# A change to a kernel

A Trainium2 kernel in raw Bass. Each change is traced through the code before it is run; then its result is given, and at the end why.

## The inputs

From the reference program:

~~~python
kernel_name = 'mk_flamingo_gated_d1_seqx_r4_27bb30'
~~~

The reference program's inputs, by name, type and shape:

~~~text
x: float32 [16, 256, 256]
ctx_1024: float32 [16, 256, 256]
g_xattn: float32 [1]
g_ffn: float32 [1]
L0_xattn_wq: float32 [256, 256]
L0_xattn_wk: float32 [256, 256]
L0_xattn_wv: float32 [256, 256]
L0_xattn_wo: float32 [256, 256]
L0_ffn_wi: float32 [1024, 256]
L0_ffn_bi: float32 [1024]
L0_ffn_wo: float32 [256, 1024]
L0_ffn_bo: float32 [256]
L0_ffn_lora_A: float32 [8, 16, 256]
L0_ffn_lora_B: float32 [8, 1024, 16]
L0_ffn_gate_w: float32 [8, 256]
L0_ffn_gate_b: float32 [8]
~~~

## The kernel

This version passes the check below. Parts that the changes do not touch are left out, as marked.

~~~python
from contextlib import ExitStack
import numpy as np
import concourse.bass as bass
from concourse import mybir
F32 = mybir.dt.float32
F32R = mybir.dt.float32r
BF16 = mybir.dt.bfloat16
I32 = mybir.dt.int32
ALU = mybir.AluOpType
ACT = mybir.ActivationFunctionType
AX = mybir.AxisListType
P = 128
BATCH, SEQ, D = 16, 256, 256
HEADS, HD = 16, 16
FF, EXPERTS, RANK = 1024, 8, 16
EPS = 1e-5
GB = 2
GT = GB * SEQ
GROUPS = BATCH // GB
TT = GT // P
DK = D // P
QUADS = HEADS // 4
HSLOT = 32
CHUNKS = FF // P
NAG = EXPERTS * RANK + EXPERTS
SPLITS = 3
SROWS = SPLITS * HD
HALF = 8
SCALE = 1.0 / float(np.sqrt(HD))
MASKED = -1e30
RSQRT_MAGIC = 0x5F3759DF
def plan(fills):
    count, where = {}, {}
    for name, bank in fills:
        where[name] = (bank, count.get(bank, 0))
        count[bank] = count.get(bank, 0) + 1
    return where, count
HEAD = [("k", 0), ("k", 1), ("xT", 0), ("xT", 1), ("q", 0), ("q", 1)]
VALUES = [("v", 0), ("v", 1)]
SCORES = []
for _b in range(GB):
    SCORES += [("S", _b, _q, _p) for _q in range(QUADS) for _p in range(3)] + [("mT", _b)]
PROBS = []
for _u in range(GB * QUADS + 1):
    if _u < GB * QUADS:
        PROBS += [("ST", _u // QUADS, _u % QUADS, _p) for _p in range(3)]
    if _u > 0:
        _v = _u - 1
        PROBS += [("AV", _v // QUADS, _v % QUADS)]
        if _v % 2:
            PROBS += [("raw", _v // QUADS, (_v % QUADS) // 2)]
    if _u == QUADS + 1:
        PROBS += [("oT", 0), ("oT", 1)]
    if _u == QUADS + 2:
        PROBS += [("nT", 0)]
TAIL = [("oT", 2), ("oT", 3), ("nT", 1)]
FFN = []
for _c in range(CHUNKS + 3):
    if _c < CHUNKS:
        FFN.append(("up1", _c))
    if 0 <= _c - 1 < CHUNKS:
        FFN.append(("up2", _c - 1))
    if 0 <= _c - 2 < CHUNKS:
        FFN.append(("split", _c - 2))
    if 0 <= _c - 3 < CHUNKS:
        FFN.append(("down", _c - 3))
FFN += [("out", 0), ("out", 1)]
MID = [("wo", 0), ("wo", 1), ("ln2",), ("x2T", 0), ("x2T", 1), ("ag", 0), ("ag", 1), ("route",), ("aT", 0), ("aT", 1)]
M_FILLS, M_COUNT = plan([(("wo", 0), 4), (("wo", 1), 5), (("x2T", 0), 6), (("x2T", 1), 7), (("ag", 0), 4),
                         (("ag", 1), 5), (("aT", 0), 6), (("aT", 1), 7)]
                        + [f for c in range(CHUNKS) for f in ((("up1", c), 4 + c % 2), (("up2", c), 4 + c % 2))]
                        + [(("down", 0), 6), (("down", 1), 7)])
def merge(a, b):
    out, i, j = [], 0, 0
    while i < len(a) or j < len(b):
        if j >= len(b) or (i < len(a) and i * len(b) <= j * len(a)):
            out.append(a[i])
            i += 1
        else:
            out.append(b[j])
            j += 1
    return out
def after(steps, at, more):
    n = steps.index(at) + 1
    return steps[:n] + more + steps[n:]
START = HEAD
_middle = merge(SCORES[10:] + PROBS, FFN[:-4])
_middle = after(_middle, ("ST", 0, 0, 2), [("next ln1",)])
_middle = after(_middle, ("ST", 0, 2, 2), [("next cx",)])
_middle = after(_middle, ("up1", CHUNKS - 1), HEAD[2:4])
_middle = after(_middle, ("AV", 1, 0), HEAD[0:2])
_middle = after(_middle, ("AV", 1, 1), HEAD[4:5])
_middle = after(_middle, ("AV", 1, 2), HEAD[5:6])
BOTH = ([("wo", 0), ("wo", 1)] + VALUES + [("ln2",)] + SCORES[:3] + [("x2T", 0), ("x2T", 1)] + SCORES[3:5]
        + [("ag", 0), ("ag", 1)] + SCORES[5:7] + [("route",)] + SCORES[7:10] + [("aT", 0), ("aT", 1)]
        + _middle + TAIL[:2] + FFN[-4:-3] + TAIL[2:] + FFN[-3:])
M_STEPS = MID + FFN
BOTH_LAST = [s for s in BOTH if s not in HEAD and s[0][:4] != "next"]
ATTENTION = [s for s in BOTH if s not in M_STEPS]
ATTENTION_0 = ATTENTION
for _n in range(3):
    ATTENTION_0 = after(ATTENTION_0, ("ST", 0, _n, 2), [("late weight", _n)])
LAST = M_STEPS
NO_FILL = ("raw", "next ln1", "next cx")
PRE_FILLS, PRE_COUNT = plan([(s, n % 3) for n, s in enumerate(START)])
_rot = [s for s in ATTENTION if s[0] not in NO_FILL + ("AV",)]
A_FILLS, A_COUNT = plan([(s, n % 3) for n, s in enumerate(_rot)]
                        + [(("AV", b, pair), 3) for b in range(GB) for pair in range(QUADS // 2)])
LAST_A_FILLS, _ = plan([(s, A_FILLS[s][0]) for s in ATTENTION if s in A_FILLS and s not in HEAD])
M_KINDS = {s[0] for s in MID + FFN}
NEWTON = 3
LN_LINKS = 5 + 4 * NEWTON
ROUTE_LINKS = 17
A_LINKS = LN_LINKS + TT
M_LINKS = LN_LINKS + ROUTE_LINKS
STACK_DMAS = 2 * DK
class Chain:
    def __init__(self, eng, sem, per):
        self.eng, self.sem, self.per, self.n, self.group = eng, sem, per, 0, 0
    def start(self, group):
        self.group, self.n = group, 0
    def link(self, ins):
        self.n += 1
        ins.then_inc(self.sem, 1)
        self.eng.wait_ge(self.sem, self.group * self.per + self.n)
def flamingo_layer(nc, x, ctxT, g_xattn, g_ffn, wqT, wkT, wvT, woT, wiT, bi, w2T, bo, abT, bT, gate_b, out):
    with ExitStack() as ctx:
        def sb(name, shape, dt):
            return ctx.enter_context(nc.sbuf_tensor(name, shape, dt))
        def sem(name):
            return ctx.enter_context(nc.semaphore(name))
        bank = [ctx.enter_context(nc.psum_tensor(f"bank{i}", [P, 512], F32)) for i in range(8)]
        def pair(name, n, cols):
            return sb(name + "_hi", [P, n, cols], F32R), sb(name + "_lo", [P, n, cols], F32R)
        wq, wk, wv = pair("wq", DK, D), pair("wk", DK, D), pair("wv", DK, D)
        wo = pair("wo", DK, D)
        ab_flat = sb("ab_flat", [P, 2 * DK * NAG + D - NAG], F32R)
        ab = [ab_flat[:, i * DK * NAG:(i + 1) * DK * NAG].rearrange("p (n c) -> p n c", n=DK) for i in range(2)]
        wb = pair("wb", 1, FF)
        wi = pair("wi", DK, FF)
        w2 = pair("w2", CHUNKS, D)
        bi_sb = sb("bi_sb", [P, CHUNKS], F32)
# ... lines 143 to 148 left out
        ident_b = sb("ident_b", [P, P], BF16)
        causal = sb("causal", [P, 1, P], BF16)
        xin = sb("xin", [P, TT, D], F32)
        cin = sb("cin", [P, DK, GT], F32)
        c_hi, c_lo = pair("c", DK, GT)
        xn = sb("xn", [P, TT, D], F32)
        xT_hi, xT_lo = pair("xT", DK, GT)
# ... lines 156 to 229 left out
        held = sem("held")
        def fill(step):
            where, count = (M_FILLS, M_COUNT) if step[0] in M_KINDS else (A_FILLS, A_COUNT)
            b, n = where[step]
            return b, n, count[b]
        def fills_until(step, g):
            if g is START:
                return PRE_FILLS[step][1] + 1
            b, n, per = fill(step)
            if isinstance(g, int) and g == GROUPS - 1 and step in LAST_A_FILLS:
                n = LAST_A_FILLS[step][1]
            return g * per + n + 1 + (0 if step[0] in M_KINDS else PRE_COUNT.get(b, 0))
        def bank_of(step, g):
            return PRE_FILLS[step][0] if g is START else fill(step)[0]
        def wait_full(eng, step, g):
            eng.wait_ge(full[bank_of(step, g)], fills_until(step, g))
        def wait_taken(eng, step, g):
            eng.wait_ge(taken[bank_of(step, g)], fills_until(step, g))
        def wait_free(eng, step, g, first):
            n = fills_until(step, g) - 1
            if not first or n > 0:
                eng.wait_ge(taken[bank_of(step, g)], n)
        def wait_earlier(eng, s, g, per, n, first):
            if not first or n > 0:
                eng.wait_ge(s, g * per + n)
        def hold(eng):
            eng.sem_inc(held, 1)
# ... lines 257 to 270 left out
        NW = len(first_weights)
        weights = first_weights + late_weights
        NSMALL = 5
# ... lines 274 to 276 left out
        heads_dram = nc.dram_tensor("heads_dram", (2, DK, HALF, 2, HD, GT), F32, kind="Internal").ap()
        block = ctx.enter_context(nc.Block())
        @block.sync
        def _(sp):
            def load_group(g):
                sp.wait_ge(xn1_ready, g)
                sp.wait_ge(c_lo_ready, g)
                hold(sp)
                sp.dma_start(xin[:], x_rows[g]).then_inc(x_loaded, 16)
                sp.dma_start(cin[:], c_cols[g]).then_inc(c_loaded, 16)
            def spill(kind, m, g):
                wait_taken(sp, (kind, m), g)
                for part in range(2):
                    sp.dma_start(heads_dram[int(kind == "k"), m, :, part],
                                 compact[:, m, part, :].bitcast(F32)).then_inc((q_spilled, k_spilled)[kind == "k"][m], 16)
            def stack(kind, g, dst, pair_at, single, single_at, s):
                for m in range(DK):
                    sp.wait_ge((q_spilled, k_spilled)[kind == "k"][m], (g + 1) * 32)
                    heads = heads_dram[int(kind == "k"), m].rearrange("h s d t -> (s d) h t")
                    for at_, part in ((pair_at, heads), (single_at, heads[HD * single:HD * (single + 1)])):
                        rows = 64 * m + at_
                        sp.dma_start(dst[rows:rows + part.shape[0], :, :].bitcast(F32), part).then_inc(s, 16)
            def stack_heads(g):
                stack("k", g, k_stack, 0, 0, 2 * HD, k_stacked)
                stack("q", g, q_stack, HD, 0, 0, q_stacked)
            def stack_max(g, b):
                wait_taken(sp, ("mT", b), g)
                for qt in range(2):
                    for m in range(DK):
                        row, head = 64 * m + SROWS, qt * HEADS + m * HALF
                        sp.dma_start(q_stack[row:row + 1, :, b * SEQ + qt * P:b * SEQ + (qt + 1) * P].bitcast(F32),
                                     max_row[head:head + HALF, b, :].bitcast(F32)).then_inc(max_stacked[b], 16)
            def store(f):
                for p in range(2):
                    sp.wait_ge(out_ready, f * 2 + p + 1)
                    hold(sp)
                    sp.dma_start(out_rows[f][:, 2 * p:2 * p + 2, :], fin[:, 2 * p:2 * p + 2, :]).then_inc(out_stored, 16)
            def load_residual(g, has_next):
                wait_full(sp, ("xT", 1), g) if has_next else wait_full(sp, ("x2T", 1), g - 1)
                hold(sp)
                sp.dma_start(xn[:], x_rows[g]).then_inc(res_loaded, 16)
            def group(g, first=False, load_next=True, has_next=True):
                for b in range(GB):
                    stack_max(g, b)
                if load_next:
                    load_group(g + 2)
                load_residual(g, has_next)
                if has_next:
                    for kind, m in (("k", 0), ("k", 1), ("q", 0), ("q", 1)):
                        spill(kind, m, g)
                    wait_full(sp, ("ST", GB - 1, QUADS - 1, 2), g)
                    hold(sp)
                    stack_heads(g + 1)
                if not first:
                    store(g - 1)
            def load_weight(n):
                src, _, stage = weights[n]
                sp.dma_start(stage, src).then_inc(w_loaded[n], 16)
            load_weight(0)
            sp.dma_start(cin[:], c_cols[0]).then_inc(c_loaded, 16)
            sp.dma_start(xin[:], x_rows[0]).then_inc(x_loaded, 16)
            for n in range(1, NW):
                load_weight(n)
            sp.dma_start(gates[:, 0:1], g_xattn.rearrange("(a b) -> a b", a=1).partition_broadcast(P)).then_inc(small_loaded, 16)
            sp.dma_start(gates[:, 1:2], g_ffn.rearrange("(a b) -> a b", a=1).partition_broadcast(P)).then_inc(small_loaded, 16)
            sp.dma_start(bi_sb[:], bi).then_inc(small_loaded, 16)
            sp.dma_start(bo2[:], bo.rearrange("(a b) -> a b", a=1).partition_broadcast(P)).then_inc(small_loaded, 16)
            sp.dma_start(gb_sb[:], gate_b.rearrange("(a b) -> a b", a=1).partition_broadcast(P)).then_inc(small_loaded, 16)
            sp.wait_ge(consts, 3)
            for kind, m in (("k", 0), ("k", 1), ("q", 0), ("q", 1)):
                spill(kind, m, START)
            stack_heads(0)
            load_group(1)
            for n in range(NW, len(weights)):
                load_weight(n)
            group(0, first=True)
            with sp.Fori(1, GROUPS - 2) as g:
                group(g)
            group(GROUPS - 2, load_next=False)
            group(GROUPS - 1, load_next=False, has_next=False)
            store(GROUPS - 1)
            sp.wait_ge(out_stored, 32 * GROUPS)
        @block.tensor
        def _(pe):
            def mm(*a, **k):
                return nc.tensor.matmul(*a, **k)
            def products(dst, lhs, rhs, tiles, more=False):
                todo = [(i, a, b) for i in range(tiles) for a, b in ((0, 0), (0, 1), (1, 0))]
                for n, (i, a, b) in enumerate(todo):
                    last = mm(dst, lhs[a](i), rhs[b](i), start=(n == 0 and not more), stop=(n == len(todo) - 1),
                              skip_group_check=more)
                return last
            def cols(pair_, lo, n):
                return [lambda i, t=t: t[:, i, lo:lo + n] for t in pair_]
            def step(s, g, f, first, first_f):
                kind = s[0]
                if kind in ("next cx", "next ln1", "ln2", "route", "split", "raw", "out"):
                    return
                if kind not in ("AV", "down"):
                    wait_free(pe, s, f if kind in M_KINDS else g, first_f if kind in M_KINDS else first)
                    ps = bank[bank_of(s, f if kind in M_KINDS else g)]
                of = 0 if g is START else g + 1
                if kind == "xT":
                    if s[1] == 0:
                        pe.wait_ge(xn1_ready, of + 1)
                    for t in range(TT):
                        last = nc.tensor.transpose(ps[:, t * P:(t + 1) * P], xn[:, t, s[1] * P:(s[1] + 1) * P], ident[:])
                elif kind == "q":
                    if s[1] == 0:
                        wait_taken(pe, ("xT", 0), g)
                        wait_taken(pe, ("xT", 1), g)
                    last = products(ps[:], cols(wq, s[1] * P, P), cols((xT_hi, xT_lo), 0, GT), DK)
                elif kind == "k":
                    if s[1] == 0:
                        pe.wait_ge(c_hi_ready, of + 1)
                        pe.wait_ge(c_lo_ready, of + 1)
                    last = products(ps[:], cols(wk, s[1] * P, P), cols((c_hi, c_lo), 0, GT), DK)
                elif kind == "v":
                    for i in range(2):
                        last = products(ps[:, i * D:(i + 1) * D], cols((c_hi, c_lo), (2 * s[1] + i) * P, P), cols(wv, 0, D), DK)
                elif kind == "S":
                    _, b, quad, part = s
                    if (b, quad, part) == (0, 0, 0):
                        pe.wait_ge(q_stacked, (g + 1) * 16 * STACK_DMAS)
                        pe.wait_ge(k_stacked, (g + 1) * 16 * STACK_DMAS)
                    rows = slice(64 * (quad // 2), 64 * (quad // 2) + SROWS)
                    heads = range(4) if part == 0 else range(2 * part - 2, 2 * part)
                    width = P if part == 0 else SEQ
                    q0 = b * SEQ + (0 if part == 0 else P)
                    for n, j in enumerate(heads):
                        h = 4 * (quad % 2) + j
                        mm(ps[:, n * width:(n + 1) * width], q_stack[rows, h, q0:q0 + P],
                           k_stack[rows, h, b * SEQ:b * SEQ + width], start=(n == 0), stop=False, skip_group_check=True)
                    edge = ps[:].rearrange("p (n w) -> p n w", w=width)[:, :, width - P:width]
                    last = mm(edge, ident_b[:], causal[:].to_broadcast([P, len(heads), P]), start=False, stop=True, skip_group_check=True)
                elif kind == "mT":
                    wait_taken(pe, ("S", s[1], QUADS - 1, 2), g)
                    last = nc.tensor.transpose(ps[0:2 * HEADS, 0:P], neg_max[:, s[1]].rearrange("p a h -> p (a h)"), ident[:])
                elif kind == "ST":
                    _, b, quad, part = s
                    if (quad, part) == (0, 0):
# ... lines 418 to 426 left out
                elif kind == "AV":
# ... lines 428 to 431 left out
                    if quad % 2 == 0:
                        wait_free(pe, ("AV", b, quad // 2), g, first)
                    c0 = (quad % 2) * SEQ
                    for kt in range(2):
                        for j in range(4):
                            src = probs[:, u % 2, j // 2, (j % 2) * SEQ:(j % 2 + 1) * SEQ] if kt == 0 else \
                                probs[:, u % 2, 2, j * P:(j + 1) * P]
                            last = mm(ps[HSLOT * j:HSLOT * (j + 1), c0 + kt * P:c0 + SEQ],
                                      v_ones[:, 2 * b + kt, 4 * quad + j, :], src,
                                      start=(kt == 0), stop=(kt == 1), skip_group_check=True)
                    last.then_inc(full[3] if quad % 2 else av_done, 1)
                    return
                elif kind == "oT":
                    t = s[1]
                    wait_taken(pe, ("AV", t // 2, 1), g)
                    for quad in range(QUADS):
                        last = nc.tensor.transpose(ps[:, quad * P:(quad + 1) * P], raw[:, quad, t * P:(t + 1) * P], ident[:])
                elif kind == "nT":
                    b = s[1]
                    wait_taken(pe, ("oT", 2 * b + 1), g)
                    for m in range(DK):
                        for i in range(2):
                            last = nc.tensor.transpose(ps[:, m * SEQ + i * P:m * SEQ + (i + 1) * P],
                                                       att[:, 2 * b + i, m * HALF:(m + 1) * HALF, :].rearrange("p h d -> p (h d)"), ident[:])
                elif kind == "wo":
                    if s[1] == 0:
                        wait_taken(pe, ("nT", 0), f)
                        wait_taken(pe, ("nT", 1), f)
                    for i in range(2):
                        last = products(ps[:, i * D:(i + 1) * D], cols((att_hi, att_lo), (2 * s[1] + i) * P, P),
                                        cols(wo, 0, D), DK)
                elif kind == "x2T":
                    if s[1] == 0:
                        pe.wait_ge(xn2_ready, f + 1)
                    for t in range(TT):
                        last = nc.tensor.transpose(ps[:, t * P:(t + 1) * P], xn[:, t, s[1] * P:(s[1] + 1) * P], ident[:])
                elif kind == "ag":
                    if s[1] == 0:
                        wait_taken(pe, ("x2T", 0), f)
                        wait_taken(pe, ("x2T", 1), f)
                    for i in range(2):
                        last = products(ps[:, i * D:(i + 1) * D], cols((xT_hi, xT_lo), (2 * s[1] + i) * P, P),
                                        [lambda j, part=part: ab_flat[:, (part * DK + j) * NAG:(part * DK + j) * NAG + D] for part in range(2)], DK)
                elif kind == "aT":
                    if s[1] == 0:
                        pe.wait_ge(routed, f + 1)
                    src = (a_first, a_diff)[s[1]]
                    for t in range(TT):
                        last = nc.tensor.transpose(ps[:, t * P:(t + 1) * P], src[:, t, :], ident[:])
                elif kind == "up1":
                    c = s[1]
                    if c == 0:
                        wait_taken(pe, ("aT", 0), f)
                        wait_taken(pe, ("aT", 1), f)
                    products(ps[:], cols(wi, c * P, P), cols((xT_hi, xT_lo), 0, GT), DK)
                    last = products(ps[:], cols(wb, c * P, P), cols((a1_hi, a1_lo), 0, GT), 1, more=True)
                elif kind == "up2":
                    last = products(ps[:], cols(wb, s[1] * P, P), cols((a2_hi, a2_lo), 0, GT), 1, more=True)
                elif kind == "down":
                    c = s[1]
                    pe.wait_ge(h_ready, f * CHUNKS + c + 1)
                    for t in range(TT):
                        p = t // 2
                        if c == 0 and t % 2 == 0:
                            wait_free(pe, ("down", p), f, first_f)
                        dst = bank[6 + p][:, (t % 2) * D:(t % 2 + 1) * D]
                        for n, (a, b) in enumerate(((h_hi, 0), (h_hi, 1), (h_lo, 0))):
                            last = mm(dst, a[:, c % 2, t * P:(t + 1) * P], w2[b][:, c, :],
                                      start=(c == 0 and t % 2 == 0 and n == 0), stop=(c == CHUNKS - 1 and n == 2),
                                      skip_group_check=True)
                        if c == CHUNKS - 1 and t % 2:
                            last.then_inc(full[6 + p], 1)
                    if c < CHUNKS - 1:
                        last.then_inc(down_done, 1)
                    return
                last.then_inc(full[bank_of(s, f if kind in M_KINDS else g)], 1)
            def steps(todo, g, first=False, first_f=False):
                for s in todo:
                    step(s, g, None if g is START else g - 1, first, first_f)
            pe.wait_ge(consts, 1)
            pe.wait_ge(w_lo, 1)
            steps(START[:4], START, first=True)
            pe.wait_ge(w_lo, 2)
            steps(START[4:], START, first=True)
            pe.wait_ge(w_lo, NW)
            pe.wait_ge(consts, 4)
            steps(ATTENTION, 0, first=True)
            pe.wait_ge(w_lo, len(weights))
            steps(BOTH, 1, first_f=True)
            with pe.Fori(2, GROUPS - 1) as g:
                steps(BOTH, g)
# ... lines 523 to 525 left out
        def _(act):
            def copy(dst, src):
                return nc.scalar.activation(dst, src, ACT.Copy)
            def split_weight(n):
                _, dst, stage = weights[n]
                act.wait_ge(w_loaded[n], 16)
                copy(dst[0][:], stage).then_inc(w_hi, 1)
            def split_context(g):
                act.wait_ge(c_loaded, 16 * (g + 1))
                copy(c_hi[:], cin[:]).then_inc(c_hi_ready, 1)
            def step(s, g, f, first, first_f):
                kind = s[0]
                if kind == "next cx":
# ... lines 539 to 541 left out
                elif kind == "xT":
                    wait_full(act, s, g)
                    copy(xT_hi[:, s[1], :], bank[bank_of(s, g)][:]).then_inc(hi_h, 1)
                elif kind in ("q", "k"):
                    wait_full(act, s, g)
# ... lines 547 to 549 left out
                    elif g is not START:
                        act.wait_ge(q_spilled[s[1]], of * 32)
                    copy(compact[:, s[1], 0, :], bank[bank_of(s, g)][:]).then_inc(hi_h, 1)
                elif kind == "v":
                    wait_full(act, s, g)
# ... lines 555 to 558 left out
                elif kind == "mT":
                    wait_full(act, s, g)
                    b = fill(s)[0]
                    copy(max_row[:, s[1], :], bank[b][0:2 * HEADS, 0:P]).then_inc(taken[b], 1)
                elif kind == "ST":
                    _, bt, quad, part = s
# ... lines 565 to 567 left out
                    if part == 0:
                        wait_earlier(act, full[3] if quad % 2 else av_done, g, GB * QUADS // 2, u // 2, first)
                    nc.scalar.activation(probs[:, u % 2, part, :], bank[b][:], ACT.Exp, scale=SCALE).then_inc(taken[b], 1)
                elif kind == "raw":
                    _, b, pair_ = s
                    wait_full(act, ("AV", b, pair_), g)
                    copy(raw[:, 2 * pair_:2 * pair_ + 2, b * SEQ:(b + 1) * SEQ],
                         bank[3][:].rearrange("p (q t) -> p q t", q=2)).then_inc(taken[3], 1)
                elif kind == "nT":
                    b = s[1]
                    wait_full(act, s, g)
                    copy(att_hi[:, :, b * SEQ:(b + 1) * SEQ],
                         bank[fill(s)[0]][:].rearrange("p (m t) -> p m t", m=DK)).then_inc(hi_n, 1)
                elif kind == "x2T":
                    wait_full(act, s, f)
                    copy(xT_hi[:, s[1], :], bank[fill(s)[0]][:]).then_inc(hi_m, 1)
                elif kind == "ag":
                    wait_full(act, s, f)
                    copy(a_all[:, 2 * s[1]:2 * s[1] + 2, :],
                         bank[fill(s)[0]][:].rearrange("p (t c) -> p t c", t=2)[:, :, 0:P]).then_inc(hi_m, 1)
                elif kind == "route":
                    act.wait_ge(logits_shifted, f + 1)
                    nc.scalar.activation(pr[:], lg[:], ACT.Exp).then_inc(exp_ready, 1)
                elif kind == "aT":
                    wait_full(act, s, f)
                    copy((a1_hi, a2_hi)[s[1]][:, 0, :], bank[fill(s)[0]][:]).then_inc(hi_m, 1)
                elif kind == "up1":
                    c = s[1]
                    b = fill(s)[0]
                    wait_full(act, s, f)
                    wait_earlier(act, sum_ready, f, CHUNKS, c - 1, first_f)
                    nc.scalar.activation(relu1[:, c % 2, :], bank[b][:], ACT.Relu, bias=bi_sb[:, c:c + 1]).then_inc(taken[b], 1)
                elif kind == "up2":
                    c = s[1]
                    b = fill(s)[0]
                    wait_full(act, s, f)
                    wait_earlier(act, sum_ready, f, CHUNKS, c, first_f)
                    nc.scalar.activation(relu2, bank[b][:], ACT.Relu, bias=bi_sb[:, c:c + 1]).then_inc(taken[b], 1)
                elif kind == "split":
                    c = s[1]
# ... lines 608 to 610 left out
                    copy(h_hi[:, c % 2, :], relu_sum[:, c % 2, :]).then_inc(h_hi_ready, 1)
            def steps(todo, g, first=False, first_f=False):
                for s in todo:
                    step(s, g, None if g is START else g - 1, first, first_f)
            split_weight(0)
            split_context(0)
            split_weight(1)
            steps(START, START, first=True)
            for n in range(2, NW):
                split_weight(n)
            act.wait_ge(small_loaded, 16 * NSMALL)
            nc.scalar.activation(tanh_g[:], gates[:], ACT.Tanh).then_inc(tanh_ready, 1)
            steps(ATTENTION_0, 0, first=True)
            steps(BOTH, 1, first_f=True)
            with act.Fori(2, GROUPS - 1) as g:
                steps(BOTH, g)
            steps(BOTH_LAST, GROUPS - 1)
            steps(LAST, GROUPS)
        @block.vector
        def _(dve):
            v = nc.vector
            chain_a = Chain(dve, dve_a, A_LINKS)
            chain_m = Chain(dve, dve_m, M_LINKS)
            def split_weight(n):
                _, dst, stage = weights[n]
                dve.wait_ge(w_hi, n + 1)
                v.tensor_tensor(dst[1][:], stage, dst[0][:], ALU.subtract).then_inc(w_lo, 1)
            def layernorm(src, chain, ready):
                for t in range(TT):
                    last = v.bn_stats(stats[:, t, :], src[:, t, :])
                chain.link(last)
                hold(dve)
                for t in range(TT):
                    last = v.bn_aggr(moments[:, t, :], stats[:, t, :])
                chain.link(last)
                ve, y, w = nt[:, 0, :], nt[:, 1, :], nt[:, 2, :]
                chain.link(v.tensor_scalar(ve, moments[:, :, 1], EPS, None, ALU.add))
                chain.link(v.tensor_scalar(y.bitcast(I32), ve.bitcast(I32), 1, None, ALU.logical_shift_right))
                chain.link(v.tensor_scalar(y.bitcast(I32), y.bitcast(I32), -1.0, float(RSQRT_MAGIC), ALU.mult, ALU.add))
                for _ in range(NEWTON):
                    chain.link(v.tensor_tensor(w, y, y, ALU.mult))
                    chain.link(v.tensor_tensor(w, w, ve, ALU.mult))
                    chain.link(v.tensor_scalar(w, w, -0.5, 1.5, ALU.mult, ALU.add))
                    chain.link(v.tensor_tensor(y, y, w, ALU.mult))
                for t in range(TT):
                    last = v.tensor_scalar(xn[:, t, :], src[:, t, :], moments[:, t, 0:1], nt[:, 1, t:t + 1], ALU.subtract, ALU.mult)
                last.then_inc(ready, 1)
            def lo_part(s, g, hi_sem, hi_count, dst, hi):
                b = fill(s)[0]
                dve.wait_ge(hi_sem, hi_count)
                v.tensor_tensor(dst, bank[b][:], hi, ALU.subtract).then_inc(taken[b], 1)
            def wide(t2):
                return t2.unsqueeze(2).to_broadcast([P, TT, EXPERTS])
            def route():
                link = chain_m.link
                mx, sm, rs, m1, k1, m2, k2 = (tk[:, i, :] for i in range(7))
                link(v.tensor_reduce(mx, lg[:], AX.X, ALU.max))
                v.tensor_tensor(lg[:], lg[:], wide(mx), ALU.subtract).then_inc(logits_shifted, 1)
                dve.wait_ge(exp_ready, chain_m.group + 1)
                link(v.tensor_reduce(sm, pr[:], AX.X, ALU.add))
                link(v.reciprocal(rs, sm))
                link(v.tensor_tensor(pr[:], pr[:], wide(rs), ALU.mult))
                link(v.tensor_reduce(m1, pr[:], AX.X, ALU.max))
                for m, k, one, p in ((m1, k1, one1, pr), (m2, k2, one2, pr2)):
                    if p is pr2:
                        link(v.scalar_tensor_tensor(out=pr2[:].rearrange("p t e -> p (t e)"), in0=one1[:].rearrange("p t e -> p (t e)"),
                                                    scalar=-2.0, in1=pr[:].rearrange("p t e -> p (t e)"), op0=ALU.mult, op1=ALU.add))
                        link(v.tensor_reduce(m2, pr2[:], AX.X, ALU.max))
                    link(v.tensor_tensor(key[:], p[:], wide(m), ALU.is_ge))
                    link(v.tensor_tensor(key[:], key[:], rank_sb[:].unsqueeze(1).to_broadcast([P, TT, EXPERTS]), ALU.mult))
                    link(v.tensor_reduce(k, key[:], AX.X, ALU.max))
                    link(v.tensor_tensor(one[:], key[:], wide(k), ALU.is_equal))
                link(v.tensor_tensor(gate_val[:], m1, m2, ALU.add))
                v.tensor_scalar(gate_val[:], gate_val[:], tanh_g[:, 1:2], None, ALU.mult)
                link(v.tensor_tensor(one2[:], one2[:], one1[:], ALU.subtract))
                for one, dst in ((one1, a_first), (one2, a_diff)):
                    last = v.tensor_tensor(dst.rearrange("p t (e r) -> p (t e) r", e=EXPERTS),
                                           a_all.rearrange("p t (e r) -> p (t e) r", e=EXPERTS),
                                           one[:].rearrange("p t e -> p (t e)").unsqueeze(2).to_broadcast([P, TT * EXPERTS, RANK]), ALU.mult)
                last.then_inc(routed, 1)
            HI_M = 6
            def step(s, g, f, first, first_f):
                kind = s[0]
                if kind == "late weight":
# ... lines 695 to 698 left out
                elif s in HEAD:
                    of = 0 if g is START else g + 1
                    order = HEAD if g is START else [x for x in BOTH if x in HEAD]
                    b = bank_of(s, g)
                    dve.wait_ge(hi_h, of * len(HEAD) + order.index(s) + 1)
                    if kind == "xT":
                        dst, hi = xT_lo[:, s[1], :], xT_hi[:, s[1], :]
                    else:
                        dst, hi = compact[:, s[1], 1, :], compact[:, s[1], 0, :]
                    v.tensor_tensor(dst, bank[b][:], hi, ALU.subtract).then_inc(taken[b], 1)
                elif kind == "S":
                    _, bt, quad, part = s
# ... lines 711 to 717 left out
                elif kind == "oT":
# ... lines 719 to 723 left out
                    v.tensor_tensor(att[:, t], heads[:, :, 0:HD], inv_sum[:, t].unsqueeze(2).to_broadcast([P, HEADS, HD]),
                                    ALU.mult).then_inc(taken[b], 1)
                elif kind == "nT":
                    b = fill(s)[0]
# ... lines 728 to 731 left out
                elif kind == "wo":
# ... lines 733 to 741 left out
                    v.scalar_tensor_tensor(out=x1[:, 2 * s[1]:2 * s[1] + 2, :].rearrange("p t d -> p (t d)"), in0=bank[b][:],
                                           scalar=tanh_g[:, 0:1], in1=xn[:, 2 * s[1]:2 * s[1] + 2, :].rearrange("p t d -> p (t d)"),
                                           op0=ALU.mult, op1=ALU.add).then_inc(taken[b], 1)
                elif kind == "ln2":
                    wait_taken(dve, ("wo", 0), f)
                    wait_taken(dve, ("wo", 1), f)
                    layernorm(x1, chain_m, xn2_ready)
                elif kind == "x2T":
                    lo_part(s, f, hi_m, f * HI_M + s[1] + 1, xT_lo[:, s[1], :], xT_hi[:, s[1], :])
                elif kind == "ag":
                    b = fill(s)[0]
                    dve.wait_ge(hi_m, f * HI_M + 2 + s[1] + 1)
                    v.tensor_tensor(lg[:, 2 * s[1]:2 * s[1] + 2, :], bank[b][:].rearrange("p (t c) -> p t c", t=2)[:, :, P:NAG],
                                    gb_sb[:].unsqueeze(1).to_broadcast([P, 2, EXPERTS]), ALU.add).then_inc(taken[b], 1)
                elif kind == "route":
                    wait_taken(dve, ("ag", 0), f)
                    wait_taken(dve, ("ag", 1), f)
                    route()
                elif kind == "aT":
                    lo_part(s, f, hi_m, f * HI_M + 4 + s[1] + 1, (a1_lo, a2_lo)[s[1]][:, 0, :], (a1_hi, a2_hi)[s[1]][:, 0, :])
                elif kind == "up2":
                    c = s[1]
                    wait_taken(dve, s, f)
                    wait_earlier(dve, h_ready, f, CHUNKS, c - 1, first_f)
                    v.tensor_tensor(relu_sum[:, c % 2, :], relu1[:, c % 2, :], relu2, ALU.add).then_inc(sum_ready, 1)
                elif kind == "out":
                    p = s[1]
# ... lines 769 to 778 left out
                    last.then_inc(out_ready, 1)
            def steps(todo, g, first=False, first_f=False):
                if g is not START:
                    chain_a.start(g)
                    chain_m.start(g - 1)
                for s in todo:
                    step(s, g, None if g is START else g - 1, first, first_f)
                assert chain_a.n in (0, A_LINKS, A_LINKS - LN_LINKS) and chain_m.n in (0, M_LINKS), (chain_a.n, chain_m.n)
# ... lines 787 to 796 left out
            dve.wait_ge(small_loaded, 16 * NSMALL)
            v.tensor_scalar(bo2[:], bo2[:], 2.0, None, ALU.mult).then_inc(dve_setup, 1)
            dve.wait_ge(dve_setup, 1)
            dve.wait_ge(tanh_ready, 1)
            steps(ATTENTION_0, 0, first=True)
            steps(BOTH, 1, first_f=True)
            with dve.Fori(2, GROUPS - 1) as g:
                steps(BOTH, g)
# ... lines 805 to 807 left out
        def _(pool):
            p_ = nc.gpsimd
            def split_context(g):
                pool.wait_ge(c_hi_ready, g + 1)
                p_.tensor_tensor(c_lo[:], cin[:], c_hi[:], ALU.subtract).then_inc(c_lo_ready, 1)
            def step(s, g, f, first, first_f):
                kind = s[0]
                if kind == "next cx":
                    split_context(g + 1)
                elif kind == "ST":
                    _, b, quad, part = s
                    wait_taken(pool, s, g)
                    hold(pool)
                    n, width = (4, P) if part == 2 else (2, SEQ)
                    blk = probs[:, (b * QUADS + quad) % 2, part, :].rearrange("p (n w) -> p n w", n=n)[:, :, 0:P]
                    p_.affine_select(out=blk, in_=blk, pattern=[[0, n], [1, P]], compare_op=ALU.is_ge, fill=0.0,
                                     base=0, channel_multiplier=-1).then_inc(masked, 1)
                elif kind == "split":
                    c = s[1]
                    pool.wait_ge(h_hi_ready, f * CHUNKS + c + 1)
                    p_.tensor_tensor(h_lo[:, c % 2, :], relu_sum[:, c % 2, :], h_hi[:, c % 2, :], ALU.subtract).then_inc(h_ready, 1)
            def steps(todo, g, first=False, first_f=False):
                for s in todo:
                    step(s, g, None if g is START else g - 1, first, first_f)
            p_.memset(ident[:], 0.0)
            p_.memset(causal[:], 0.0).then_inc(pool_step, 1)
            pool.wait_ge(pool_step, 1)
            p_.affine_select(out=ident[:], in_=ident[:], pattern=[[-1, P]], compare_op=ALU.not_equal, fill=1.0,
                             base=0, channel_multiplier=1)
            p_.affine_select(out=causal[:], in_=causal[:], pattern=[[0, 1], [-1, P]], compare_op=ALU.is_ge, fill=MASKED,
                             base=0, channel_multiplier=1).then_inc(pool_step, 1)
            pool.wait_ge(pool_step, 2)
            p_.tensor_copy(ident_b[:], ident[:]).then_inc(consts, 1)
            split_context(0)
            pool.wait_ge(c_lo_ready, 1)
            for n, half in enumerate((32, 96)):
                p_.memset(k_stack[half:half + 32, :, :].bitcast(F32), 1.0).then_inc(consts, 1)
                pool.wait_ge(consts, n + 2)
            p_.memset(v_ones[:], 1.0)
            p_.memset(ab_flat[:, 2 * DK * NAG:].bitcast(F32), 0.0).then_inc(consts, 1)
            steps(ATTENTION, 0, first=True)
            steps(BOTH, 1, first_f=True)
            with pool.Fori(2, GROUPS - 1) as g:
                steps(BOTH, g)
            steps(BOTH_LAST, GROUPS - 1)
            steps(LAST, GROUPS)
def kernel(x, ctx_1024, g_xattn, g_ffn, L0_xattn_wq, L0_xattn_wk, L0_xattn_wv, L0_xattn_wo, L0_ffn_wi, L0_ffn_bi,
           L0_ffn_wo, L0_ffn_bo, L0_ffn_lora_A, L0_ffn_lora_B, L0_ffn_gate_w, L0_ffn_gate_b):
    import concourse.bacc as bacc
    from concourse.bass_utils import run_bass_kernel_spmd
    def lay(a):
        return np.ascontiguousarray(a)
    x = np.asarray(x)
    arrays = {
# ... lines 862 to 878 left out
    args = [nc.dram_tensor(f"in_{n}", a.shape, mybir.dt.from_np(a.dtype), kind="ExternalInput").ap() for n, a in arrays.items()]
    out = nc.dram_tensor("out", (BATCH * SEQ, D), F32, kind="ExternalOutput").ap()
# ... lines 881 to 884 left out
~~~

## The check

Each version is built for the chip and then run in the instruction-level simulator with its race detector on. The run must end, and the outputs must be finite and agree with the reference within bounds. A version can fail by a data race, a semaphore race, a deadlock, NaN or inf, wrong values, a read of memory that it has not written, or a refusal by the build. The simulator fills memory that was never written with NaN and refuses most reads of bytes that still belong to an earlier tile. The race detector takes semaphore waits and drains, with what follows from them, as order. Queue order serves between TensorE's matmuls and transposes, except in the row-tile case below; on another engine it does not order a compute instruction's write after an earlier compute instruction's read, whatever the distance. It also counts as data races, when nothing orders them, two engines on one PSUM bank and 32-partition quadrant, reads included; two matmuls from different row tiles of one tiling mode into one bank and quadrant; and two Pool instructions in which different Q7 cores both read or both write the same 16 partitions, the cores being counted from each operand's start partition. A wait on an engine's compute instruction covers its earlier compute instructions. Most reads of SBUF or PSUM bytes last written under another tensor's name are refused, padding included.

## Change 1, to the kernel above

~~~diff
--- before.py
+++ after.py
@@ -65,7 +65,8 @@
     if 0 <= _c - 3 < CHUNKS:
         FFN.append(("down", _c - 3))
 FFN += [("out", 0), ("out", 1)]
-MID = [("wo", 0), ("wo", 1), ("ln2",), ("x2T", 0), ("x2T", 1), ("ag", 0), ("ag", 1), ("route",), ("aT", 0), ("aT", 1)]
+EARLY_UPS = (0, 1)
+MID = [("wo", 0), ("wo", 1), ("ln2",), ("x2T", 0), ("x2T", 1), ("ag", 0), ("ag", 1), ("route",), ("wi", 0), ("wi", 1), ("aT", 0), ("aT", 1)]
 M_FILLS, M_COUNT = plan([(("wo", 0), 4), (("wo", 1), 5), (("x2T", 0), 6), (("x2T", 1), 7), (("ag", 0), 4),
                          (("ag", 1), 5), (("aT", 0), 6), (("aT", 1), 7)]
                         + [f for c in range(CHUNKS) for f in ((("up1", c), 4 + c % 2), (("up2", c), 4 + c % 2))]
@@ -88,12 +89,12 @@
 _middle = after(_middle, ("ST", 0, 0, 2), [("next ln1",)])
 _middle = after(_middle, ("ST", 0, 2, 2), [("next cx",)])
 _middle = after(_middle, ("up1", CHUNKS - 1), HEAD[2:4])
-_middle = after(_middle, ("AV", 1, 0), HEAD[0:2])
-_middle = after(_middle, ("AV", 1, 1), HEAD[4:5])
-_middle = after(_middle, ("AV", 1, 2), HEAD[5:6])
+_middle = after(_middle, ("ST", 1, 0, 2), HEAD[0:2])
+_middle = after(_middle, ("ST", 1, 2, 0), HEAD[4:5])
+_middle = after(_middle, ("ST", 1, 2, 2), HEAD[5:6])
 BOTH = ([("wo", 0), ("wo", 1)] + VALUES + [("ln2",)] + SCORES[:3] + [("x2T", 0), ("x2T", 1)] + SCORES[3:5]
-        + [("ag", 0), ("ag", 1)] + SCORES[5:7] + [("route",)] + SCORES[7:10] + [("aT", 0), ("aT", 1)]
-        + _middle + TAIL[:2] + FFN[-4:-3] + TAIL[2:] + FFN[-3:])
+        + [("ag", 0), ("ag", 1), ("route",)] + SCORES[5:8] + [("wi", 0), ("wi", 1)] + SCORES[8:10]
+        + [("aT", 0), ("aT", 1)] + _middle + TAIL[:2] + FFN[-4:-3] + TAIL[2:] + FFN[-3:])
 M_STEPS = MID + FFN
 BOTH_LAST = [s for s in BOTH if s not in HEAD and s[0][:4] != "next"]
 ATTENTION = [s for s in BOTH if s not in M_STEPS]
@@ -109,7 +110,7 @@
 LAST_A_FILLS, _ = plan([(s, A_FILLS[s][0]) for s in ATTENTION if s in A_FILLS and s not in HEAD])
 M_KINDS = {s[0] for s in MID + FFN}
 NEWTON = 3
-LN_LINKS = 5 + 4 * NEWTON
+LN_LINKS = 5 + 3 * NEWTON
 ROUTE_LINKS = 17
 A_LINKS = LN_LINKS + TT
 M_LINKS = LN_LINKS + ROUTE_LINKS
@@ -320,10 +321,13 @@
                     stack_max(g, b)
                 if load_next:
                     load_group(g + 2)
+                if has_next:
+                    spill("k", 0, g)
+                    spill("k", 1, g)
                 load_residual(g, has_next)
                 if has_next:
-                    for kind, m in (("k", 0), ("k", 1), ("q", 0), ("q", 1)):
-                        spill(kind, m, g)
+                    spill("q", 0, g)
+                    spill("q", 1, g)
                     wait_full(sp, ("ST", GB - 1, QUADS - 1, 2), g)
                     hold(sp)
                     stack_heads(g + 1)
@@ -372,8 +376,13 @@
                 kind = s[0]
                 if kind in ("next cx", "next ln1", "ln2", "route", "split", "raw", "out"):
                     return
+                if kind == "wi":
+                    wait_free(pe, ("up1", s[1]), f, first_f)
+                    products(bank[fill(("up1", s[1]))[0]][:], cols(wi, s[1] * P, P), cols((xT_hi, xT_lo), 0, GT), DK)
+                    return
                 if kind not in ("AV", "down"):
-                    wait_free(pe, s, f if kind in M_KINDS else g, first_f if kind in M_KINDS else first)
+                    if not (kind == "up1" and s[1] in EARLY_UPS):
+                        wait_free(pe, s, f if kind in M_KINDS else g, first_f if kind in M_KINDS else first)
                     ps = bank[bank_of(s, f if kind in M_KINDS else g)]
                 of = 0 if g is START else g + 1
                 if kind == "xT":
@@ -483,7 +492,8 @@
                     if c == 0:
                         wait_taken(pe, ("aT", 0), f)
                         wait_taken(pe, ("aT", 1), f)
-                    products(ps[:], cols(wi, c * P, P), cols((xT_hi, xT_lo), 0, GT), DK)
+                    if c not in EARLY_UPS:
+                        products(ps[:], cols(wi, c * P, P), cols((xT_hi, xT_lo), 0, GT), DK)
                     last = products(ps[:], cols(wb, c * P, P), cols((a1_hi, a1_lo), 0, GT), 1, more=True)
                 elif kind == "up2":
                     last = products(ps[:], cols(wb, s[1] * P, P), cols((a2_hi, a2_lo), 0, GT), 1, more=True)
@@ -649,9 +659,8 @@
                 chain.link(v.tensor_scalar(y.bitcast(I32), y.bitcast(I32), -1.0, float(RSQRT_MAGIC), ALU.mult, ALU.add))
                 for _ in range(NEWTON):
                     chain.link(v.tensor_tensor(w, y, y, ALU.mult))
-                    chain.link(v.tensor_tensor(w, w, ve, ALU.mult))
-                    chain.link(v.tensor_scalar(w, w, -0.5, 1.5, ALU.mult, ALU.add))
-                    chain.link(v.tensor_tensor(y, y, w, ALU.mult))
+                    chain.link(v.scalar_tensor_tensor(out=w, in0=w, scalar=-0.5, in1=ve, op0=ALU.mult, op1=ALU.mult))
+                    chain.link(v.scalar_tensor_tensor(out=y, in0=w, scalar=1.5, in1=y, op0=ALU.add, op1=ALU.mult))
                 for t in range(TT):
                     last = v.tensor_scalar(xn[:, t, :], src[:, t, :], moments[:, t, 0:1], nt[:, 1, t:t + 1], ALU.subtract, ALU.mult)
                 last.then_inc(ready, 1)
@@ -834,7 +843,7 @@
             pool.wait_ge(pool_step, 1)
             p_.affine_select(out=ident[:], in_=ident[:], pattern=[[-1, P]], compare_op=ALU.not_equal, fill=1.0,
                              base=0, channel_multiplier=1)
-            p_.affine_select(out=causal[:], in_=causal[:], pattern=[[0, 1], [-1, P]], compare_op=ALU.is_ge, fill=MASKED,
+            p_.affine_select(out=causal[:, 0, :], in_=causal[:, 0, :], pattern=[[-1, P]], compare_op=ALU.is_ge, fill=MASKED,
                              base=0, channel_multiplier=1).then_inc(pool_step, 1)
             pool.wait_ge(pool_step, 2)
             p_.tensor_copy(ident_b[:], ident[:]).then_inc(consts, 1)
~~~

### Trace

1. The hunks in order.
 - `MID`, `EARLY_UPS`: new steps `("wi", 0)` and `("wi", 1)` between `route` and `aT`.
 - `_middle`, `BOTH`: next-group k and q steps move, which changes the rotation over banks 0–2. `route` goes before `SCORES[5:8]`, and `wi` after them.
 - `LN_LINKS`: 17 becomes 14, the period of `dve_a` and `dve_m`.
 - Sync `group`: the k spills precede `load_residual` (`compact`, `heads_dram`, `xn`).
 - PE `step`: a `wi` branch on banks 4 and 5; `up1` 0 and 1 lose `wait_free` and their first products.
 - `layernorm`: two `scalar_tensor_tensor` ops per Newton round, on `nt`.
 - `causal`: a 2-D operand instead of a 3-D one.

2. Do all engines accept the `wi` step? `M_KINDS` and `M_STEPS` come from `MID + FFN`, so `wi` is absent from `ATTENTION` and `_rot` and present in `BOTH`, `BOTH_LAST` and `LAST`. PE returns before `bank_of(s, ...)`, and the branch looks up `fill(("up1", s[1]))`, which exists. The printed ACT, DVE and Pool branches do not match `wi`; some branches are left out. `M_FILLS` is unchanged, so no count shifts.

3. Bank 4 fills per FFN group are wo0 (0), ag0 (1), up1 0 (2), up2 0 (3), and so on to up2 6 (9), so the period is 10. `wi` 0 at f=0 waits `taken[4] >= 2`; at f=3 it waits `>= 32`. Who supplies the second increment? DVE's `ag` does, after `dve.wait_ge(hi_m, ...)`, which follows ACT's copy from the same bank into `a_all`. Both readers of ag0 are therefore ordered before the write. Bank 5 is the same with wo1 and ag1.

4. May the accumulation be split in time? `wi` runs `products(..., DK)`: 6 matmuls, the first with `start=True`. Later `up1` 0 adds 3 with `more=True`, hence `start=False`. The Trainium skill's PSUM page says a start clears the written-bits of its own bank and written quadrants only, and that a later matmul without it adds where the bits are set. Between the two come `SCORES[8:10]` (banks 0–2), `aT` (banks 6, 7), `SCORES[10:]` work, and for chunk 1 also the work of chunk 0 in bank 4. Nothing touches bank 4 between `wi` 0 and `up1` 0, nor bank 5 between `wi` 1 and `up1` 1. Only the last `up1` matmul increments `full`, so ACT's Relu waits for the complete sum. Dropping `wait_free` at `up1` 0 and 1 is covered by the same wait in `wi`.

5. Are the operands of `wi` ready and still intact? `ag` 0 on PE waits `wait_taken` of x2T 0 and x2T 1, and those increments come from DVE's `xT_lo` write, itself after ACT's `xT_hi`. The `wi` weights are covered by `pe.wait_ge(w_lo, len(weights))` before the first `BOTH`. The next writer of `xT` follows the transposes after `up1` 7 and waits for their `full`; these reads end earlier. All `wi` matmuls use 128 rows, and the row-tiled S matmuls go to other banks.

6. Can moving `route` deadlock? DVE waits its own `ag` increments, then `exp_ready`; ACT's `route` waits `logits_shifted`, and its earlier list items are wo through ag1 and the first scores. Neither needs S 5–7. PE may stall on `taken` for those scores until DVE leaves `route`, then continues. `aT` waits `routed` as before. No circle forms. `pr`, `tk` and `key` are chained by links, `a_all` by `hi_m`, so the S steps between were not needed for order.

7. Place the moved HEAD steps. The two merged lists have 55 and 30 items; `up1` 7 is item 22 of the second. It is emitted when i*30 > 1210, so at i=41, after 25 items of `PROBS`. Counting 3, 4, 5, 4, 5 per quad, item 25 is `AV(1,0)`; `ST(1,0,2)` is item 19 and `ST(1,2,0)` item 28. So k0, k1 come first, then xT0, xT1, then q0, then q1. Both `hi_h` indices and ACT's order derive from that list, and q still follows xT.

8. Is the context ready for an earlier k? `next cx` follows `ST(0,2,2)`, item 10 of `PROBS` at the latest, and PE waits `c_hi_ready` and `c_lo_ready` at g+2. The rotation is rebuilt by `plan`, and every fill waits for the previous take of its bank, so the new bank numbers stay consistent; `LAST_A_FILLS` uses the same banks.

9. The spills: k's `compact` write shown waits `q_spilled[s[1]]` at `of * 32`; the k-side lines for q are partly left out. If q waits for the k spill, could sync hold it up? Sync reaches `spill("k", 0, g)` after `stack_max` (mT 1, item 16 of the merge, earlier than any `ST`) and `load_group`, whose `xn1_ready` and `c_lo_ready` come from `next ln1` and `next cx`, all earlier than q0. Then `load_residual` waits xT 1 full, which PE gives without q. The spill of `heads_dram` follows earlier stack reads: PE passed `k_stacked` and `q_stacked` at S(0,0,0) before making k. With `has_next=False` only the residual load remains.

10. The residual DMA still waits for `wait_full(sp, ("xT", 1), g)`, after PE's last read of `xn`. Its position behind the k spills delays it only; k does not need it.

11. Newton: w = y·y, then w = (w·−0.5)·ve, then y = (w+1.5)·y, the same y(1.5 − 0.5·ve·y²) within rounding. Every op is linked, so in-place use of w and y is waited for. Links: 5 + 3·3 = 14, matching `LN_LINKS`. `M_LINKS` is 31: 14 plus route's 17. `A_LINKS` is 18, and the assert's alternative stays TT = 4. The START layernorm call is left out; a period drawn from the constant follows it. Operands are SBUF slices of one tensor, starting in one quadrant.

12. `causal[:, 0, :]` is the same 128 elements; the value is p − i in both forms, and the size-1 dimension had step 0. The later `to_broadcast` reads are unchanged, and `pool_step` still gates.

13. Weighing: no fault is met in the printed lines. The riskiest new access is the `wi` write to banks 4 and 5, closed by `wait_free(pe, ("up1", s[1]), f, first_f)`; next is q's reuse of `compact`, whose wait is partly unseen but keeps its list order. The forecast is a pass.

Verdict before the run: it passes the check (chance of passing: 89 in 100).

### Result

The version passed the check.

## Why change 1 passed

A near version deadlocked:

~~~text
DeadlockException: Deadlock detected!
simulate(): machine quiescent with 17 timeline(s) still parked — deadlock:
  core 0 I-113: parked on SemWait { wait: SyncWait { sync_type: semaphore, id: 102, ant_name: Some("full2"), wait_mode: sem_ge_imm, wait_value: Some(19), wait_reg: None }, receive_overhead_ns: 0 }
  core 0 I-3367: parked on SemWait { wait: SyncWait { sync_type: semaphore, id: 100, ant_name: Some("full0"), wait_mode: sem_ge_imm, wait_value: Some(19), wait_reg: None }, receive_overhead_ns: 4 }
[cut]
~~~

From that version to this one:

~~~diff
--- before.py
+++ after.py
@@ -91,6 +91,6 @@
 _middle = after(_middle, ("up1", CHUNKS - 1), HEAD[2:4])
 _middle = after(_middle, ("ST", 1, 0, 2), HEAD[0:2])
-_middle = after(_middle, ("AV", 1, 0), HEAD[4:5])
-_middle = after(_middle, ("AV", 1, 1), HEAD[5:6])
+_middle = after(_middle, ("ST", 1, 2, 0), HEAD[4:5])
+_middle = after(_middle, ("ST", 1, 2, 2), HEAD[5:6])
 BOTH = ([("wo", 0), ("wo", 1)] + VALUES + [("ln2",)] + SCORES[:3] + [("x2T", 0), ("x2T", 1)] + SCORES[3:5]
         + [("ag", 0), ("ag", 1), ("route",)] + SCORES[5:8] + [("wi", 0), ("wi", 1)] + SCORES[8:10]
@@ -322,8 +322,11 @@
                 if load_next:
                     load_group(g + 2)
+                if has_next:
+                    spill("k", 0, g)
+                    spill("k", 1, g)
                 load_residual(g, has_next)
                 if has_next:
-                    for kind, m in (("k", 0), ("k", 1), ("q", 0), ("q", 1)):
-                        spill(kind, m, g)
+                    spill("q", 0, g)
+                    spill("q", 1, g)
                     wait_full(sp, ("ST", GB - 1, QUADS - 1, 2), g)
                     hold(sp)
~~~

It could most easily have broken in the place of q among the next group's steps. On PE, q 0 runs, before its matmuls, `wait_taken(pe, ("xT", 0), g)` and the same for xT 1, and those counts follow only from PE's own transposes, so q must stand after xT in PE's list. That rule comes from the code.

`_middle` puts xT after `("up1", CHUNKS - 1)`. That step is item 22 (from 0) of the second list and is emitted when i = 41, directly behind `("AV", 1, 0)`. `("ST", 1, 2, 0)` is PROBS item 28, so `_middle = after(_middle, ("ST", 1, 2, 0), HEAD[4:5])` keeps q 0 behind xT 1.

The near version put q 0 after `("AV", 1, 0)`, hence before `up1` 7 and xT: PE waits for transposes queued behind its own wait. The message fits in group 0. In that order q 0 is rotation place 48, bank 0, and xT 1 place 50, bank 2. Each is that bank's 17th fill after two START fills, so each waits for 19. The wait on `full2` is likely sync's in `load_residual`, and that on `full0` likely ACT's for q 0.

The kernel before the change had q 0 after `("AV", 1, 1)`, item 31, also behind xT.

On a chip. No chip run of this version is shown, and a pass in the simulator leaves that open.

The trace in hindsight. The forecast was right. Step 7 decided it: its counts (55 and 30 items, i=41, 25 items of `PROBS`, items 19, 25 and 28) recount correctly and give k, xT, q.

Step 9 is false twice. "mT 1, item 16 of the merge": it is item 16 of the first list and item 25 of the merge, nine FFN steps coming before it; it still precedes every `ST`. "With has_next=False only the residual load remains": `stack_max` and `store(g - 1)` run as well. Step 1 calls `LN_LINKS` the period of `dve_a` and `dve_m`; the periods are `A_LINKS` and `M_LINKS`, 18 and 31, as step 11 has them.

Step 2 rested on unseen branches of `step`, step 8 on ACT's unseen `next cx` branch, step 9 on the partly unseen `compact` waits, and step 11 on the unseen START layernorm. The pass settles these for the simulator's run.

To carry over. When steps are re-anchored in a merged instruction list, compute the merged position of each anchor and check that every step still follows the steps on its own engine whose results it waits for. Here q had to stay behind xT.
